# A change to a kernel

A Trainium2 kernel in Tile. Each change is traced through the code before it is run; then its result is given, and at the end why.

## The inputs

From the reference program:

~~~python
kernel_name = 'mk_gnn_preln_d2_gnn_r16_6fbc54'
~~~

The reference program's inputs, by name, type and shape:

~~~text
x: float32 [6250, 64]
src: int32 [200000]
dst: int32 [200000]
edge_attr_16: float32 [200000, 16]
L0_gnn_Wl1: float32 [64, 64]
L0_gnn_Wr1: float32 [64, 64]
L0_gnn_a1: float32 [4, 16]
L0_gnn_b1: float32 [64]
L0_gnn_Wl2: float32 [64, 64]
L0_gnn_Wr2: float32 [64, 64]
L0_gnn_a2: float32 [4, 16]
L0_gnn_b2: float32 [64]
L0_gnn_Wl3: float32 [64, 64]
L0_gnn_Wr3: float32 [64, 64]
L0_gnn_a3: float32 [4, 16]
L0_gnn_b3: float32 [64]
L1_gnn_W_edge: float32 [64, 16]
L1_gnn_b_edge: float32 [64]
L1_gnn_W1: float32 [64, 64]
L1_gnn_b1: float32 [64]
L1_gnn_gamma: float32 [64]
L1_gnn_beta: float32 [64]
L1_gnn_W2: float32 [64, 64]
L1_gnn_b2: float32 [64]
~~~

## The kernel

This version passes the check below. Parts that the changes do not touch are left out, as marked.

~~~python
import math
from contextlib import ExitStack
import concourse.bass as bass
import concourse.tile as tile
from concourse import mybir
from concourse.masks import make_identity
F32 = mybir.dt.float32
BF = mybir.dt.bfloat16
F8 = mybir.dt.float8e4
I32 = mybir.dt.int32
U32 = mybir.dt.uint32
AF = mybir.ActivationFunctionType
ALU = mybir.AluOpType
AX = mybir.AxisListType
ET = mybir.EngineType
P = 128
N = 6250
E = 200000
C = 64
H = 4
O = 16
DE = 16
NB = (N + P - 1) // P
# ... lines 24 to 28 left out
T = 34
WB = 2
# ... lines 31 to 34 left out
QC = [30, 18, 16, 15, 15, 14, 14, 13, 13, 12, 12, 12, 12, 11, 11, 11, 11, 10, 10, 10, 10, 10, 9,
      9, 9, 9, 9, 8, 8, 8, 8, 8, 7, 7, 7, 7, 7, 6, 6, 6, 6, 6, 5, 5, 5, 4, 4, 3, 3]
QX = max(QC)
QM = max(QC[1:])
W = C + H
RW = 3 * W
SX = T + QX
QO = 4
LO = QO + QX
CO = LO + T // 2
R2 = CO + SX // 2 + 1
KB = 15
PG_N = 7
NPG = (T + PG_N - 1) // PG_N
def degree_caps():
# ... lines 50 to 59 left out
    for b in range(NB):
        for k in range(159):
            mu = N * over[k]
            sd = math.sqrt(mu * (1.0 - over[k]))
            if mu < 2e-3 or (b > 0 and mu + 5.0 * sd <= b * P):
                caps.append(k)
                break
    return caps
CAPS = degree_caps()
DMX = max(CAPS)
GROUPS = [(0, 5), (5, 14), (14, 24), (24, 36), (36, NB)]
# ... lines 71 to 82 stand in the diff
for _b in range(NB):
    QOFF.append(QOFF[-1] + QC[_b])
QTOT = QOFF[-1]
def gnn_kernel(tc, a, out, dbg=None):
    with ExitStack() as ctx:
        _gnn(ctx, tc, tc.nc, a, out, dbg)
def _gnn(ctx, tc, nc, a, out, dbg):
    def pool(name, bufs, **kw):
        return ctx.enter_context(tc.tile_pool(name=name, bufs=bufs, **kw))
    PS = bass.MemoryType.PSUM
    dram = pool("dram", 1, space=bass.MemoryType.DRAM)
# ... lines 94 to 99 left out
    def scatter(table, idx, i, group):
        s = nc.gpsimd.indirect_dma_start(
            out=table, out_offset=bass.IndirectOffsetOnAxis(ap=idx, axis=0),
            in_=i, in_offset=None,
        )
        s = getattr(s, "ins", s)
        tc.declare_no_dep(s, group=group, reason="disjoint rows")
        tc.add_to_no_dep_group(group, s)
    tabs = [dram.tile([NP, RW], F32, name=f"tab{l}") for l in range(4)]
    tabv = [t.rearrange("n (k c) -> (n k) c", k=3) for t in tabs]
    xxr = dram.tile([NP, C + W], F32, name="xxr")
    rec_d = dram.tile([NP, 4], I32, name="rec_d")
    cod_d = [dram.tile([P, T + QC[b]], BF, name=f"cod_d{b}") for b in range(NB)]
    ea_d = dram.tile([NB, P, P // 2 * 3 * DE], BF, name="ea_d")
    y1_d = dram.tile([C, NP], F32, name="y1_d")
    h_d = dram.tile([NB, P, C], F32, name="h_d")
    x2_d = dram.tile([NB, P, C], F32, name="x2_d")
    rec2_d = dram.tile([NP, R2], I32, name="rec2_d")
    loc_d = dram.tile([NB, T, P], BF, name="loc_d")
# ... lines 119 to 125 stand in the diff
    nc.vector.tensor_copy(identb, ident)
    epsc = const.tile([P, 1], F32, name="epsc")
    nc.gpsimd.memset(epsc, 1e-5)
    bbc = const.tile([P, 3, C], F32, name="bbc")
    for l in range(3):
        nc.scalar.dma_start(bbc[:, l, :], a[f"L0_gnn_b{l + 1}"].partition_broadcast(P))
    bebc = const.tile([P, C], F32, name="bebc")
    b2bc = const.tile([P, C], F32, name="b2bc")
    nc.scalar.dma_start(bebc, a["L1_gnn_b_edge"].partition_broadcast(P))
    nc.scalar.dma_start(b2bc, a["L1_gnn_b2"].partition_broadcast(P))
    colp = const.tile([C, 5], F32, name="colp")
    for i, n in enumerate(("L1_gnn_b1", "L1_gnn_gamma", "L1_gnn_beta", "L0_gnn_b1", "L0_gnn_b2")):
# ... lines 138 to 143 left out
    rexp = const.tile([T, 2, P], BF, name="rexp")
    ip = const.tile([P, WB], F32, name="ip")
    recS = const.tile([P, NB, 4], I32, name="recS")
    degs = const.tile([P, NB], F32, name="degs")
    rec2 = const.tile([P, NB, 4], I32, name="rec2")
    rptr = const.tile([P, NB], I32, name="rptr")
    wedge = const.tile([6 * DE, C], BF, name="wedge")
# ... lines 151 to 153 left out
    padm = const.tile([P, 1], F32, name="padm")
    padr = const.tile([P, W], F32, name="padr")
    def layer_norm_relu(pl, xin, o, nb, nm):
        st = pl.tile([P, nb, 4], F32, tag="ln_st", name=f"st{nm}")
        sq = pl.tile([P, nb, C], F32, tag="ln_sq", name=f"sq{nm}")
        nc.vector.tensor_reduce(st[:, :, 0], xin, AX.X, ALU.add)
        nc.vector.tensor_scalar(st[:, :, 0], st[:, :, 0], 1.0 / C, None, ALU.mult)
        nc.vector.tensor_tensor(o, xin, st[:, :, 0:1].to_broadcast([P, nb, C]), ALU.subtract)
        nc.vector.tensor_tensor(sq, o, o, ALU.mult)
        nc.vector.tensor_reduce(st[:, :, 1], sq, AX.X, ALU.add)
        nc.scalar.activation(st[:, :, 2], st[:, :, 1], AF.Sqrt, bias=epsc, scale=1.0 / C)
        nc.vector.reciprocal(st[:, :, 3], st[:, :, 2])
        nc.vector.scalar_tensor_tensor(
            o, o, 0.0, st[:, :, 3:4].to_broadcast([P, nb, C]), ALU.max, ALU.mult
        )
    def split(ro, src_ps, tmp):
        rb = ro[:, W:W + 3 * W // 2].bitcast(BF).rearrange("p (s c) -> p s c", s=3)
        nc.scalar.copy(rb[:, 0, :], src_ps)
        nc.scalar.copy(ro[:, 0:W], src_ps)
        nc.vector.tensor_tensor(tmp, ro[:, 0:W], rb[:, 0, :], ALU.subtract)
        nc.scalar.copy(rb[:, 1, :], tmp)
        nc.vector.tensor_tensor(rb[:, 2, :], tmp, rb[:, 1, :], ALU.subtract)
    with ExitStack() as sx:
        sp = sx.enter_context(tc.tile_pool(name="sp", bufs=1))
        sw = sx.enter_context(tc.tile_pool(name="sw", bufs=2))
        pp = sx.enter_context(tc.tile_pool(name="pp", bufs=2, space=PS))
        pk = sx.enter_context(tc.tile_pool(name="pk", bufs=1, space=PS))
        ax = ExitStack()
        sa = ax.enter_context(tc.tile_pool(name="sa", bufs=1))
        saw = ax.enter_context(tc.tile_pool(name="saw", bufs=2))
# ... lines 184 to 201 left out
        iob = sp.tile([P, P], BF, name="iob")
        iof = sp.tile([P, P], F32, name="iof")
        lt = sp.tile([P, P], BF, name="lt")
# ... lines 205 to 227 left out
        nc.vector.tensor_scalar(hd, hd, float(O - 1), None, ALU.is_le)
# ... lines 229 to 350 left out
        def ranks(val, nm, rkp):
            v = sp.tile([P, NB], F32, name=f"rv{nm}")
            nc.vector.tensor_scalar(v, val, float(P - 1), None, ALU.min)
            oh = rkp.tile([P, NB, P], BF, tag="rk_oh", name=f"rk_oh{nm}")
# ... lines 355 to 404 left out
        if True:
# ... lines 406 to 410 left out
            tv = tabs[0].rearrange("(p b) c -> p b c", p=P)
            for b in range(NB):
# ... lines 413 to 416 left out
                po = pt[:, 256:256 + 2 * W]
# ... lines 418 to 453 left out
        for gi, (b0, b1) in enumerate(GROUPS):
            D = -(-CAPS[b0] // 8) * 8
# ... lines 456 to 556 left out
            nc.vector.tensor_scalar(
                picks[:, b0:b1, :], y, (1 << KB) - 1, None, ALU.bitwise_and
# ... lines 559 to 562 left out
        nc.vector.tensor_reduce(L, has_, AX.X, ALU.add)
        nc.vector.tensor_tensor(L, degs, L, ALU.subtract)
# ... lines 565 to 572 left out
        codes = recb[:, :, CO:CO + SX // 2].bitcast(BF)
        at = sb.tile([P, NB, T], I32, name="at")
        nc.vector.tensor_scalar(at, picks, P - 1, None, ALU.bitwise_and)
        nc.vector.tensor_scalar(codes[:, :, 0:T], at, -1.0, None, ALU.add)
        li = sb.tile([P, NB, QX], I32, name="li")
        nc.vector.tensor_copy(li, lv[:, :, 0:QX])
        nc.vector.tensor_scalar(at[:, :, 0:QX], li, P - 1, None, ALU.bitwise_and)
        nc.vector.tensor_scalar(codes[:, :, T:SX], at[:, :, 0:QX], -1.0, None, ALU.add)
        lz = sb.tile([P, NB, QX], I32, name="lz")
        nc.vector.tensor_scalar(lz, li, 0.0, float(N + P), ALU.is_equal, ALU.mult)
        nc.vector.tensor_scalar(li, li, 7, None, ALU.logical_shift_right)
        nc.vector.scalar_tensor_tensor(li, li, -float(P), lz, ALU.add, ALU.add)
        rows(recb[:, :, QO:QO + QX], li, 3.0, sb, [P, NB, QX], "li")
# ... lines 586 to 595 left out
        nc.vector.tensor_tensor(
            picks, picks, wp[:, None, :].to_broadcast([P, NB, T]), ALU.bitwise_xor
        )
        nc.vector.tensor_scalar(picks, picks, 7, None, ALU.logical_shift_right)
        nc.vector.tensor_tensor(recb[:, :, LO:CO].bitcast(BF), picks, none, ALU.add)
        for b in range(NB):
            scatter(rec2_d, rr2[:, b:b + 1], recb[:, b, :], "rec2")
        rs = sb.tile([P, NB, R2], I32, name="rs")
        nc.sync.dma_start(rs, rec2_d.rearrange("(p b) f -> p b f", p=P))
        nc.vector.tensor_copy(rec2, rs[:, :, 0:4])
        nc.vector.tensor_copy(rptr, rs[:, :, R2 - 1])
        for b in range(NB):
            nc.scalar.dma_start(
                cod_d[b], rs[:, b, CO:CO + SX // 2].bitcast(BF)[:, 0:T + QC[b]]
# ... lines 610 to 612 left out
        for b0 in range(0, NB, 8):
            nb = min(8, NB - b0)
            pl_ = pp.tile([T, 8, P], BF, tag="pt", name=f"plo{b0}")
            for b in range(nb):
                nc.tensor.transpose(
                    pl_[:, b, :], rs[:, b0 + b, LO:CO].bitcast(BF), identb
                )
            lo_s = sw.tile([T, 8, P], BF, tag="lo_s", name=f"lo_s{b0}")
            nc.scalar.copy(lo_s[:, :nb, :], pl_[:, :nb, :])
            ms_s = sw.tile([T, 8, P], BF, tag="ms_s", name=f"ms_s{b0}")
# ... lines 623 to 625 left out
            nc.sync.dma_start(loc_d[b0:b0 + nb].rearrange("b t n -> t b n"), lo_s[:, :nb, :])
            nc.sync.dma_start(msk_d[b0:b0 + nb].rearrange("b t n -> t b n"), ms_s[:, :nb, :])
        capr = sb.tile([1, 2, NB], F32, name="capr")
        for i, caps in enumerate((CAPS, QC)):
            b = 0
            while b < NB:
# ... lines 632 to 634 left out
                nc.gpsimd.memset(capr[:, i, b:e], float(caps[b]))
# ... lines 636 to 638 left out
        nc.vector.tensor_tensor(viol[:, 1, :], rec2[0:1, :, 2], capr[:, 1, :], ALU.is_gt)
        flag = sb.tile([1, 1], F32, name="flag")
        nc.vector.tensor_reduce(flag, viol, AX.XY, ALU.add)
        nc.vector.tensor_copy(flagi, flag)
        if dbg is not None:
            nc.sync.dma_start(dbg["rs"], rs)
            nc.sync.dma_start(dbg["recS"], recS)
            nc.sync.dma_start(dbg["flag"], flagi)
# ... lines 647 to 701 stand in the diff
                        ALU.is_equal,
                    )
            def keep_one_hot(i):
                nc.gpsimd.dma_start(
                    oh_d[ORDER[i]], st[i]["oh"].rearrange("p k t n -> p (k t n)")
                )
# ... lines 708 to 714 stand in the diff
                s, b = st[i], ORDER[i]
                for j in range(j0, min(j1, QC[b])):
                    gather(s["gq"][:, j, :], tabv[l], qidx[:, QOFF[b] + j:QOFF[b] + j + 1])
            def own(i):
                s, b = st[i], ORDER[i]
                xg = s["xg"] = wk.tile([P, C + W], F32, tag="xg", name=f"xg{l}_{i}", bufs=5)
                gather(xg, xxr.rearrange("n (k c) -> (n k) c", k=3), rec2[:, b, 1:2])
                nc.sync.dma_start(x_d[b], xg[:, 0:C])
            def pgather(i, k_):
                s = st[i]
                if k_ == 0:
                    s["g"] = gp.tile([P, T, W], F32, tag="g", name=f"g{l}_{i}", bufs=3)
                t0 = k_ * PG_N
                n = min(PG_N, T - t0)
                pp = s["pp"] = pg.tile([P, PG_N, W], F32, tag="pp", name=f"pp{l}_{i}_{k_}")
                for t in range(t0, t0 + n):
                    for k in range(WB):
                        for x in range(3):
                            nc.tensor.matmul(
                                pp[:, t - t0, :], s["oh"][:, k, t, :], tb[:, WL[t] + k, x, :],
                                start=(k == 0 and x == 0), stop=(k == WB - 1 and x == 2),
                            )
                nc.scalar.copy(s["g"][:, t0:t0 + n, :], pp[:, :n, :])
# ... lines 738 to 747 stand in the diff
                )
                nc.vector.tensor_tensor(
                    z[:, T:S, :], s["gq"][:, :q, 0:C], xr.to_broadcast([P, q, C]), ALU.add
                )
                s["lt"] = plt.tile([P, 3, P], F32, tag="lt", name=f"lt{l}_{i}")
                s["pw"] = {}
            def trans(i, gk):
                s, S = st[i], S_(i)
                s0 = gk * 8
                if s0 >= S:
                    return
                n = min(8, S - s0)
                zt = pz.tile([P, 4, P], F32, tag="zt", name=f"zt{l}_{i}_{gk}")
                for k in range((n + 1) // 2):
                    m = min(2, n - 2 * k)
                    nc.tensor.transpose(
                        zt[:m * C, k, :],
                        s["z"][:, s0 + 2 * k:s0 + 2 * k + m, :].rearrange("p s c -> p (s c)"),
                        ident,
                    )
                zr = s[f"zr{gk}"] = wk.tile(
                    [P, 4, P], F32, tag="zr", name=f"zr{l}_{i}_{gk}", bufs=3
                )
                full = n // 2
                if full:
                    nc.scalar.activation(zr[:, :full, :], zt[:, :full, :], AF.Relu)
                if n % 2:
                    nc.scalar.activation(zr[:C, full, :], zt[:C, full, :], AF.Relu)
            def logits(i, gk):
                s, S = st[i], S_(i)
                s0 = gk * 8
                if s0 >= S:
                    return
                n = min(8, S - s0)
                zr, x, j = s[f"zr{gk}"], gk // 4, gk % 4
                if j == 0:
                    w = s["pw"][x] = 32 * ((n + 1) // 2)
                    if x < 2:
                        nc.tensor.matmul(
                            s["lt"][:w, x, :], rexp[:, x, :w], s["mt"], start=True, stop=False
                        )
                for k in range((n + 1) // 2):
                    m = min(2, n - 2 * k)
                    s1 = s0 + 2 * k
                    nc.tensor.matmul(
                        s["lt"][32 * k:32 * k + 32, x, :], abj[:m * C, l, j, :], zr[:m * C, k, :],
                        start=(x == 2 and j == 0), stop=(j == 3 or s1 + 8 >= S),
                        tile_position=(0, 32 * k),
                    )
            def logits_out(i):
                s = st[i]
                lts = s["lts"] = wk.tile([P, 3, P], F32, tag="lts", name=f"lts{l}_{i}", bufs=1)
                ns, nf = len(s["pw"]), sum(v == P for v in s["pw"].values())
                nc.scalar.copy(lts[:, :nf, :], s["lt"][:, :nf, :])
                if nf < ns:
                    w = s["pw"][nf]
                    nc.scalar.copy(lts[:w, nf, :], s["lt"][:w, nf, :])
            def logits_back(i):
                s = st[i]
                s["L"] = pl.tile([P, 3, P], F32, tag="L", name=f"L{l}_{i}")
                for x, w in s["pw"].items():
# ... lines 809 to 823 stand in the diff
                for x in s["pw"]:
                    n = min(32, S - 32 * x)
                    lv = s["L"][:, x, :].rearrange("p (k j c) -> p j k c", k=4, j=4)
                    ev = e[:, 32 * x:32 * x + n, :].rearrange("p s h -> p (s h)")
                    fj, r = n // 8, n % 8
                    parts = []
                    if fj:
                        parts.append((
                            ev[:, :32 * fj].rearrange("p (j k c) -> p j k c", k=4, c=8), lv[:, :fj]
                        ))
                    if r // 2:
                        parts.append((
# ... lines 836 to 840 left out
                    if r % 2:
                        o = 32 * fj + 8 * (r // 2)
                        parts.append((ev[:, o:o + H], lv[:, fj, r // 2, 0:H]))
                    for d, v in parts:
                        nc.vector.tensor_tensor(d, d, v, ALU.add)
                m = s["m"] = wk.tile([P, H], F32, tag="m", name=f"m{l}_{i}")
                nc.vector.tensor_reduce(
                    m, e[:, :S, :].rearrange("p s h -> p h s"), AX.X, ALU.max, negate=True
                )
            def expo(i):
                s, S = st[i], S_(i)
                e = s["e"]
                sm = s["sm"] = wk.tile([P, H], F32, tag="sm", name=f"sm{l}_{i}", bufs=3)
                for h in range(H):
                    nc.scalar.activation(
                        e[:, :S, h], e[:, :S, h], AF.Exp, bias=s["m"][:, h:h + 1], scale=1.0,
                        accum_out=sm[:, h:h + 1],
                    )
            def weigh(i):
                s, S = st[i], S_(i)
                for lo, hi, g in ((0, T, s["g"]), (T, S, s["gq"])):
                    nc.vector.tensor_tensor(
                        s["z"][:, lo:hi, :].rearrange("p s (h o) -> p s h o", h=H),
                        g[:, :hi - lo, 0:C].rearrange("p s (h o) -> p s h o", h=H),
                        s["e"][:, lo:hi, :, None].to_broadcast([P, hi - lo, H, O]), ALU.mult,
                    )
            def total(i):
                s, S = st[i], S_(i)
                s["U"] = wk.tile([P, C], F32, tag="U", name=f"U{l}_{i}")
                nc.vector.tensor_reduce(
                    s["U"], s["z"][:, :S, :].rearrange("p s c -> p c s"), AX.X, ALU.add
                )
            def denom(i, k):
                s = st[i]
                if k == 0:
                    s["qd"] = wk.tile([P, H], F32, tag="qd", name=f"qd{l}_{i}")
# ... lines 877 to 879 left out
            def divide(i):
                s = st[i]
                o = s["o"] = wk.tile([P, C], F32, tag="o", name=f"o{l}_{i}")
                nc.vector.tensor_tensor(
                    o.rearrange("p (h c) -> p h c", h=H),
                    s["U"].rearrange("p (h c) -> p h c", h=H),
                    s["qd"][:, :, None].to_broadcast([P, H, O]), ALU.mult,
                )
            def fin_t(i):
                s = st[i]
                f = s["f"] = pf.tile([P, 512], F32, tag="f", name=f"f{l}_{i}")
                nc.tensor.transpose(f[:C, :P], s["o"], ident)
                s["ht"] = wk.tile([C, P], F32, tag="ht", name=f"ht{l}_{i}")
# ... lines 893 to 900 left out
            def fin_c(i):
                s, b = st[i], ORDER[i]
                po = s["f"][:, 256:256 + 2 * W]
                ro = s["ro"] = ros[i % 3]
                if b == NB - 1:
                    nc.vector.scalar_tensor_tensor(
                        po[:, 0:W], po[:, 0:W], padm, padr, ALU.mult, ALU.add
                    )
                rb = s["rb"] = ro[:, W:W + 3 * W // 2].bitcast(BF).rearrange(
                    "p (s c) -> p s c", s=3
# ... lines 911 to 918 stand in the diff
                s["r1"] = wk.tile([P, W], F32, tag="r1", name=f"r1{l}_{i}")
                nc.vector.tensor_tensor(s["r1"], s["ro"][:, 0:W], s["rb"][:, 0, :], ALU.subtract)
                nc.scalar.copy(s["rb"][:, 1, :], s["r1"])
            def fin_e(i):
                s = st[i]
# ... lines 924 to 966 stand in the diff
            lead = 4
            bigat = ORDER.index(0)
            bigfrom = 8
            bigq = 0
            def pool_work(i):
                nonlocal bigq
                if i < NB and i != bigat:
                    left_tile(i)
                    left(i, 0, QM)
                if i == bigfrom:
                    left_tile(bigat)
                if bigfrom <= i <= bigat:
                    upto = -(-QX * (i - bigfrom + 1) // (bigat - bigfrom + 1))
                    left(bigat, bigq, upto)
# ... lines 981 to 1001 stand in the diff
                for i in range(NB + 4):
                    A, B = i + 2, i + 1
                    if i + 3 < NB:
                        load(i + 3)
                    if i + lead < NB:
                        pool_work(i + lead)
                    if l < 2:
# ... lines 1009 to 1019 stand in the diff
                    do(expo, i)
                    do(pgather, A, 2)
                    do(denom, i - 1, 0)
# ... lines 1023 to 1031 stand in the diff
                    do(trans, B, 2)
                    do(trans, B, 3)
                    do(pgather, A, 3)
# ... lines 1035 to 1042 stand in the diff
                    do(trans, B, 5)
                    if l < 2:
                        do(fin_t, i - 1)
                    do(pgather, A, 4)
                    if l == 0:
                        do(keep_one_hot, A)
                    do(logits, B, 4)
                    do(logits, B, 5)
                    if l < 2:
                        do(fin_p, i - 1)
                    for k in range(6, ng):
                        do(trans, B, k)
                        do(logits, B, k)
# ... lines 1056 to 1061 stand in the diff
        pt = psum.tile([P, 512], F32, tag="pt", name=f"ptg{nm}{b}")
        nc.tensor.transpose(pt[:C, :P], o, ident)
        ht = wk.tile([C, P], F32, tag="ht", name=f"htg{nm}{b}")
        nc.scalar.copy(ht, pt[:C, :P])
        nc.tensor.matmul(pt[:C, 256:256 + P], w1t, ht, start=True, stop=True)
        nc.scalar.activation(
            y1[:, b * P:(b + 1) * P], pt[:C, 256:256 + P], AF.Identity, bias=colp[:, 0:1],
            scale=1.0,
        )
    def tail(wk, big, psum, y1, x2, ids, nm):
# ... lines 1072 to 1081 left out
        nc.vector.tensor_tensor(mv[:, 3:4], colp[:, 2:3], mv[:, 3:4], ALU.subtract)
        for b in range(NB):
# ... lines 1084 to 1087 left out
            po = psum.tile([P, 512], F32, tag="pt", name=f"pof{nm}{b}")
            nc.tensor.matmul(po[:, 0:C], r, w2t, start=True, stop=True)
            o = wk.tile([P, C], F32, tag="o", name=f"of{nm}{b}")
            nc.vector.tensor_tensor(o, po[:, 0:C], x2[:, b, :], ALU.add)
            nc.vector.tensor_tensor(o, o, b2bc, ALU.add)
            scatter(out, ids[:, b, :], o, f"out{nm}")
    srcv = a["src"].rearrange("(k s) -> k s", s=1)
    def src_rows(wk, sl, D, nm):
        hi = wk.tile([P, DMX], I32, tag="hi", name=f"hi{nm}")
        nc.vector.tensor_scalar(hi[:, :D], sl[:, :D], 7, None, ALU.logical_shift_right)
        nc.vector.tensor_scalar(sl[:, :D], sl[:, :D], P - 1, None, ALU.bitwise_and)
        nc.vector.scalar_tensor_tensor(
            sl[:, :D], sl[:, :D], float(NB), hi[:, :D], ALU.mult, ALU.add
        )
        nc.vector.tensor_scalar(sl[:, :D], sl[:, :D], 3.0, None, ALU.mult)
    def gine():
        hf = P // 2
        eav = a["edge_attr_16"]
        with ExitStack() as mx:
            def gpool(name, bufs, **kw):
                return mx.enter_context(tc.tile_pool(name=name, bufs=bufs, **kw))
            one = gpool("oneg", 1)
            gp = gpool("gpg", 2)
            wk = gpool("wkg2", 2)
            pg = gpool("pgg", 2, space=PS)
            pm = gpool("pmg", 3, space=PS)
            pl = gpool("plg", 2, space=PS)
            pf = gpool("pfg", 1, space=PS)
            tb = one.tile([P, NB, 3, C], BF, name="tb3")
            tbv = tabs[3].rearrange("(p b) c -> p b c", p=P)
            for b0 in range(0, NB, 13):
                b1 = min(NB, b0 + 13)
                nc.sync.dma_start(
                    tb[:, b0:b1].rearrange("p b s c -> p b (s c)").bitcast(F32),
                    tbv[:, b0:b1, W:W + 3 * C // 2],
# ... lines 1123 to 1125 left out
            eats = [one.tile([P, TH, 6 * DE], BF, name=f"eat{k}") for k in range(4)]
            ohps = [one.tile([P, TH, 2, SX], BF, name=f"ohp{k}") for k in range(4)]
            for t in eats + ohps:
                nc.gpsimd.memset(t, 0.0)
            st = [dict() for _ in range(NB)]
            def S_(i):
                return T + QC[ORDER[i]]
            def D_(i):
                return min(hf, S_(i))
            def load(i):
                s, b = st[i], ORDER[i]
                s["oh"] = gp.tile([P, WB, T, P], F8, tag="oh", name=f"ohg{i}")
                nc.sync.dma_start(s["oh"].rearrange("p k t n -> p (k t n)"), oh_d[b])
                s["hh"] = wk.tile([P, C], F32, tag="hh", name=f"hh{i}")
                nc.sync.dma_start(s["hh"], h_d[b])
            def attrs(i):
                eg = st[i]["eg"] = gp.tile([P, hf, DE], F32, tag="eg", name=f"eg{i}", bufs=2)
                D = D_(i)
                gather(
                    eg[:, :D, :].rearrange("p d c -> p (d c)"), eav,
                    rptr[:, ORDER[i]:ORDER[i] + 1],
                )
            def attrs_split(i, k):
                s, D = st[i], D_(i)
                eg = s["eg"][:, :D, :]
                if k == 0:
                    s["es"] = gp.tile([P, hf, 3, DE], BF, tag="es", name=f"es{i}", bufs=1)
                es = s["es"][:, :D]
                if k == 0:
                    nc.scalar.copy(es[:, :, 0, :], eg)
                elif k == 1:
                    nc.vector.tensor_tensor(eg, eg, es[:, :, 0, :], ALU.subtract)
                    nc.vector.tensor_copy(es[:, :, 1, :], eg)
                else:
                    nc.vector.tensor_tensor(es[:, :, 2, :], eg, es[:, :, 1, :], ALU.subtract)
                    nc.sync.dma_start(
                        ea_d[ORDER[i], :, 0:3 * DE * D], es.rearrange("p d s c -> p (d s c)")
                    )
            def attrs_read(i, h):
                b, D, S = ORDER[i], D_(i), S_(i)
                e = eats[(NH * i + h) % len(eats)]
                ct = st[i]["ct", h] = gp.tile([P, TH, SX], BF, tag="ct", name=f"ct{i}_{h}", bufs=3)
# ... lines 1168 to 1177 left out
            def expand(i, h):
                S = S_(i)
# ... lines 1180 to 1191 left out
            def permute(i, h, k):
                s, S = st[i], S_(i)
# ... lines 1194 to 1207 left out
            def left(i):
                s, b = st[i], ORDER[i]
                q = QC[b]
                if b == 0:
                    s["gq"] = one.tile([P, QX, C], F32, name="gq0_3")
                else:
                    s["gq"] = gp.tile([P, QM, C], F32, tag="gq", name=f"gq3_{i}", bufs=3)
# ... lines 1215 to 1255 left out
                nc.vector.tensor_tensor(U[:, 0, :], U[:, 0, :], s["hh"], ALU.add)
# ... lines 1257 to 1272 left out
            def do(f, i, *x):
                if 0 <= i < NB:
                    f(i, *x)
# ... lines 1276 to 1303 left out
        with ExitStack() as mx:
            mp = mx.enter_context(tc.tile_pool(name="mp", bufs=1))
            wk = mx.enter_context(tc.tile_pool(name="wkt", bufs=4))
            psum = mx.enter_context(tc.tile_pool(name="psumt", bufs=4, space=PS))
            y1 = mp.tile([C, NP], F32, name="y1")
            x2 = mp.tile([P, NB, C], F32, name="x2")
# ... lines 1310 to 1319 left out
    def general_path():
        with ExitStack() as mx:
            mp = mx.enter_context(tc.tile_pool(name="gmp", bufs=1))
            wk = mx.enter_context(tc.tile_pool(name="wkg", bufs=1))
            psum = mx.enter_context(tc.tile_pool(name="psumg", bufs=2, space=PS))
# ... lines 1325 to 1339 left out
            xg = mp.tile([P, NB, C + W], F32, name="xgg")
# ... lines 1341 to 1355 left out
            S = mp.tile([P, H], F32, name="Sd")
            m = mp.tile([P, H], F32, name="md")
            for l in range(4):
                with tc.For_i(0, NB) as bi:
# ... lines 1360 to 1362 left out
                    if l < 3:
                        nc.vector.tensor_copy(xrb[:, None, :], xg[:, bass.ds(bi, 1), C:2 * C])
                        nc.vector.memset(S, 0.0)
                        nc.vector.memset(m, -BIG)
                    nd = nc.values_load(bmr[0:1, bass.ds(bi, 1)], min_val=1, max_val=E)
                    with tc.For_i(0, nd):
                        nc.vector.tensor_scalar(eposi, epos, float(E), None, ALU.min)
# ... lines 1370 to 1373 left out
                        gather(g, tabv[l], sl[:, 0:1])
                        z = wk.tile([P, C], F32, tag="z", name=f"zd{l}")
                        live = wk.tile([P, 1], F32, tag="live", name=f"lv{l}")
                        nc.vector.tensor_scalar(live, left_, 0.5, None, ALU.is_gt)
                        if l < 3:
# ... lines 1379 to 1382 left out
                            nc.vector.tensor_reduce(
                                e, z.rearrange("p (h o) -> p h o", h=H), AX.X, ALU.add
# ... lines 1385 to 1391 left out
                            nc.vector.tensor_tensor(mo[:, 0, :], m, mn, ALU.subtract)
                            nc.vector.tensor_tensor(mo[:, 1, :], e, mn, ALU.subtract)
                            nc.vector.tensor_copy(m, mn)
                            nc.scalar.activation(mo, mo, AF.Exp)
                            nc.vector.tensor_tensor(S, S, mo[:, 0, :], ALU.mult)
                            nc.vector.tensor_tensor(S, S, mo[:, 1, :], ALU.add)
                            u4 = U.rearrange("p (h o) -> p h o", h=H)
                            g4 = g.rearrange("p (h o) -> p h o", h=H)
                            nc.vector.tensor_tensor(
                                u4, u4, mo[:, 0, :, None].to_broadcast([P, H, O]), ALU.mult
                            )
                            nc.vector.tensor_tensor(
                                g4, g4, mo[:, 1, :, None].to_broadcast([P, H, O]), ALU.mult
                            )
                            nc.vector.tensor_tensor(U, U, g, ALU.add)
                        else:
# ... lines 1408 to 1412 left out
                            nc.scalar.copy(et, pt[:DE, :P])
# ... lines 1414 to 1420 left out
                        nc.vector.tensor_scalar(left_, left_, 1.0, None, ALU.subtract)
                    nc.vector.tensor_copy(uall[:, bass.ds(bi, 1), :], U[:, None, :])
                    if l < 3:
                        nc.vector.tensor_copy(sall[:, bass.ds(bi, 1), :], S[:, None, :])
# ... lines 1425 to 1428 left out
                nc.vector.tensor_tensor(
                    sall, sall, has[:, :, None].to_broadcast([P, NB, H]), ALU.mult
                )
                for b in range(NB):
                    o = wk.tile([P, C], F32, tag="o", name=f"og{l}_{b}")
                    nc.vector.tensor_tensor(
                        o.rearrange("p (h c) -> p h c", h=H),
                        uall[:, b, :].rearrange("p (h c) -> p h c", h=H),
                        sall[:, b, :, None].to_broadcast([P, H, O]), ALU.mult,
                    )
                    nc.vector.tensor_tensor(o, o, bbc[:, l, :], ALU.add)
                    ro = wk.tile([P, RW], F32, tag="ro", name=f"rog{l}_{b}", bufs=2)
                    nc.gpsimd.memset(ro, 0.0)
                    if l < 2:
                        nc.vector.tensor_scalar(o, o, 0.0, None, ALU.max)
                        pt = psum.tile([P, 512], F32, tag="pt", name=f"ptg{l}_{b}")
                        nc.tensor.transpose(pt[:C, :P], o, ident)
                        ht = wk.tile([C, P], F32, tag="ht", name=f"htd{l}_{b}")
                        nc.scalar.copy(ht, pt[:C, :P])
                        po = pt[:, 256:256 + 2 * W]
                        nc.tensor.matmul(po, ht, wide[:, l + 1, :], start=True, stop=True)
                        nc.scalar.copy(ro[:, 0:W], po[:, 0:W])
                        nc.scalar.copy(xg[:, b, C:], po[:, W:])
                    else:
                        nc.vector.tensor_tensor(xg[:, b, 0:C], xg[:, b, 0:C], o, ALU.add)
                        layer_norm_relu(
                            wk, xg[:, b:b + 1, 0:C], xg[:, b:b + 1, C:2 * C], 1, f"g{b}"
                        )
                        nc.vector.tensor_tensor(ro[:, 0:C], xg[:, b, C:2 * C], bebc, ALU.add)
                    scatter(tabv[l + 1], recS[:, b, 3:4], ro, f"g{l + 1}")
            y1 = mp.tile([C, NP], F32, name="y1g")
            for b in range(NB):
                finish_gine(wk, psum, b, uall[:, b, :], xg[:, b, C:2 * C], y1, "g")
# ... lines 1462 to 1469 stand in the diff
_INS = [
    "x", "src", "dst", "edge_attr_16",
    "L0_gnn_Wl1", "L0_gnn_Wr1", "L0_gnn_a1", "L0_gnn_b1",
    "L0_gnn_Wl2", "L0_gnn_Wr2", "L0_gnn_a2", "L0_gnn_b2",
    "L0_gnn_Wl3", "L0_gnn_Wr3", "L0_gnn_a3", "L0_gnn_b3",
    "L1_gnn_W_edge", "L1_gnn_b_edge", "L1_gnn_W1", "L1_gnn_b1",
    "L1_gnn_gamma", "L1_gnn_beta", "L1_gnn_W2", "L1_gnn_b2",
# ... lines 1477 to 1504 left out
~~~

## The check

Each version is built for the chip and then run in the instruction-level simulator with its race detector on. The run must end, and the outputs must be finite and agree with the reference within bounds. A version can fail by a data race, a semaphore race, a deadlock, NaN or inf, wrong values, a read of memory that it has not written, or a refusal by the build. The simulator fills memory that was never written with NaN and refuses most reads of bytes that still belong to an earlier tile. Tile gives a tile its slot at its first write; tiles of one tag take their slots in the order in which the code first writes them, while other ready work may be reordered; a deadlock over slots is found when the kernel is built. The race detector takes semaphore waits and drains, with what follows from them, as order. Queue order serves between TensorE's matmuls and transposes, except in the row-tile case below; on another engine it does not order a compute instruction's write after an earlier compute instruction's read, whatever the distance. It also counts as data races, when nothing orders them, two engines on one PSUM bank and 32-partition quadrant, reads included; two matmuls from different row tiles of one tiling mode into one bank and quadrant; and two Pool instructions in which different Q7 cores both read or both write the same 16 partitions, the cores being counted from each operand's start partition. A wait on an engine's compute instruction covers its earlier compute instructions. Most reads of SBUF or PSUM bytes last written under another tensor's name are refused, padding included.

## Change 1, to the kernel above

~~~diff
--- before.py
+++ after.py
@@ -71,12 +71,12 @@
 OFFS = [0]
 for _c in CAPS:
     OFFS.append(OFFS[-1] + _c)
-ORDER = []
-_rest = list(range(1, NB))
+ORDER = [NB - 1, NB - 2, NB - 3]
+_rest = list(range(1, NB - 3))
 while _rest:
-    ORDER.append(_rest.pop())
+    ORDER.append(_rest.pop(0))
     if _rest:
-        ORDER.append(_rest.pop(0))
+        ORDER.append(_rest.pop())
 BIGPOS = 40
 ORDER.insert(BIGPOS, 0)
 QOFF = [0]
@@ -119,7 +119,7 @@
     msk_d = dram.tile([NB, T, P], BF, name="msk_d")
     oh_d = dram.tile([NB, P, WB * T * P], F8, name="oh_d")
     x_d = dram.tile([NB, P, C], F32, name="x_d")
-    xr_d = [dram.tile([NB, P, W], F32, name=f"xr_d{l}") for l in range(3)]
+    xr_d = [dram.tile([NB, P, C], F32, name=f"xr_d{l}") for l in range(3)]
     ident = const.tile([P, P], F32, name="ident")
     make_identity(nc, ident)
     identb = const.tile([P, P], BF, name="identb")
@@ -647,55 +647,56 @@
             nc.sync.dma_start(dbg["lv"], lv)
     if dbg is not None:
         return
-    def gat_layer(l):
+    def gat_pools(lx):
+        def lpool(name, bufs, **kw):
+            return lx.enter_context(tc.tile_pool(name=name, bufs=bufs, **kw))
+        q = dict(
+            one=lpool("one", 1), gp=lpool("gp", 2), wk=lpool("wk", 2), pg=lpool("pg", 2, space=PS),
+            pz=lpool("pz", 3, space=PS), plt=lpool("plt", 1, space=PS),
+            pl=lpool("pl", 1, space=PS), pf=lpool("pf", 1, space=PS), ros=[],
+        )
+        for k in range(3):
+            r = q["one"].tile([P, RW], F32, name=f"ros{k}")
+            nc.gpsimd.memset(r, 0.0)
+            q["ros"].append(r)
+        return q
+    def gat_layer(l, pools):
         with ExitStack() as lx:
-            def lpool(name, bufs, **kw):
-                return lx.enter_context(tc.tile_pool(name=f"{name}{l}", bufs=bufs, **kw))
-            one = lpool("one", 1)
-            gp = lpool("gp", 2)
-            wk = lpool("wk", 2)
-            pg = lpool("pg", 2, space=PS)
-            pz = lpool("pz", 3, space=PS)
-            plt = lpool("plt", 1, space=PS)
-            pl = lpool("pl", 1, space=PS)
-            pf = lpool("pf", 1, space=PS)
-            tb = one.tile([P, NB, 3, W], BF, name=f"tb{l}")
+            lo_p = lx.enter_context(tc.tile_pool(name=f"own{l}", bufs=1))
+            one, gp, wk, pg, pz, plt, pl, pf, ros = (
+                pools[n] for n in ("one", "gp", "wk", "pg", "pz", "plt", "pl", "pf", "ros")
+            )
             tbv = tabs[l].rearrange("(p b) c -> p b c", p=P)
-            for b0 in range(0, NB, 13):
-                b1 = min(NB, b0 + 13)
-                nc.sync.dma_start(
-                    tb[:, b0:b1].rearrange("p b s c -> p b (s c)").bitcast(F32),
-                    tbv[:, b0:b1, W:W + 3 * W // 2],
-                )
-            ros = []
-            if l < 2:
-                for k in range(3):
-                    r = one.tile([P, RW], F32, name=f"ros{l}_{k}")
-                    nc.gpsimd.memset(r, 0.0)
-                    ros.append(r)
+            tb2 = one.tile([P, NB, 2 * P], BF, tag="tb", name=f"tb{l}")
+            tb = tb2[:, :, 0:3 * W].rearrange("p b (s c) -> p b s c", s=3)
+            def load_table():
+                for b0 in range(NB - 7, -1, -7):
+                    nc.sync.dma_start(
+                        tb2[:, b0:b0 + 7, :].bitcast(F32), tbv[:, b0:b0 + 7, W:W + P]
+                    )
             st = [dict() for _ in range(NB)]
             def S_(i):
                 return T + QC[ORDER[i]]
             def load(i):
                 s, b = st[i], ORDER[i]
                 if l == 0:
-                    s["lb"] = gp.tile([P, T * P], BF, tag="lb", name=f"lb{i}", bufs=1)
+                    s["lb"] = lo_p.tile([P, T * P], BF, tag="lb", name=f"lb{i}")
                     nc.sync.dma_start(
                         s["lb"], loc_d[b].rearrange("t n -> (t n)").partition_broadcast(P)
                     )
                 else:
-                    s["oh"] = gp.tile([P, WB, T, P], F8, tag="oh", name=f"oh{l}_{i}", bufs=3)
+                    s["oh"] = lo_p.tile([P, WB, T, P], F8, tag="oh", name=f"oh{l}_{i}", bufs=2)
                     nc.sync.dma_start(s["oh"].rearrange("p k t n -> p (k t n)"), oh_d[b])
                 s["mt"] = wk.tile([T, P], BF, tag="mt", name=f"mt{l}_{i}", bufs=4)
                 nc.sync.dma_start(s["mt"], msk_d[b])
                 if l > 0:
                     xg = s["xg"] = wk.tile([P, C + W], F32, tag="xg", name=f"xg{l}_{i}", bufs=5)
-                    nc.sync.dma_start(xg[:, C:], xr_d[l][b])
+                    nc.sync.dma_start(xg[:, C:2 * C], xr_d[l][b])
                     if l == 2:
                         nc.sync.dma_start(xg[:, 0:C], x_d[b])
             def one_hot(i):
                 s, b = st[i], ORDER[i]
-                oh = s["oh"] = gp.tile([P, WB, T, P], BF, tag="oh", name=f"oh{l}_{i}")
+                oh = s["oh"] = lo_p.tile([P, WB, T, P], BF, tag="oh", name=f"oh{l}_{i}", bufs=2)
                 for k in range(WB):
                     nc.vector.tensor_scalar(
                         oh[:, k].rearrange("p t n -> p (t n)"), s["lb"], ip[:, k:k + 1], None,
@@ -708,7 +709,7 @@
             def left_tile(i):
                 s, b = st[i], ORDER[i]
                 if b == 0:
-                    s["gq"] = one.tile([P, QX, W], F32, name=f"gq0_{l}")
+                    s["gq"] = one.tile([P, QX, W], F32, tag="gq0", name=f"gq0_{l}")
                 else:
                     s["gq"] = gp.tile([P, QM, W], F32, tag="gq", name=f"gq{l}_{i}", bufs=4)
             def left(i, j0, j1):
@@ -738,10 +739,7 @@
             def add_dst(i):
                 s, S = st[i], S_(i)
                 q = S - T
-                if q > QM:
-                    z = s["z"] = one.tile([P, S, C], F32, name=f"z0_{l}")
-                else:
-                    z = s["z"] = gp.tile([P, T + QM, C], F32, tag="z", name=f"z{l}_{i}", bufs=3)
+                z = s["z"] = gp.tile([P, SX, C], F32, tag="z", name=f"z{l}_{i}", bufs=3)
                 xr = s["xg"][:, None, C:2 * C]
                 nc.vector.tensor_tensor(
                     z[:, :T, :], s["g"][:, :, 0:C], xr.to_broadcast([P, T, C]), ALU.add
@@ -809,15 +807,9 @@
                     nc.tensor.transpose(s["L"][:, x, :w], s["lts"][:w, x, :], ident[:w, :w])
             def lin(i):
                 s, S = st[i], S_(i)
-                q = S - T
-                e = s["e"] = wk.tile([P, T + QX, H], F32, tag="e", name=f"e{l}_{i}")
-                ar = s["xg"][:, None, 2 * C:]
-                nc.vector.tensor_tensor(
-                    e[:, :T, :], s["g"][:, :, C:], ar.to_broadcast([P, T, H]), ALU.add
-                )
-                nc.vector.tensor_tensor(
-                    e[:, T:S, :], s["gq"][:, :q, C:], ar.to_broadcast([P, q, H]), ALU.add
-                )
+                e = s["e"] = wk.tile([P, SX, H], F32, tag="e", name=f"e{l}_{i}")
+                nc.scalar.copy(e[:, :T, :], s["g"][:, :, C:])
+                nc.scalar.copy(e[:, T:S, :], s["gq"][:, :S - T, C:])
             def top(i):
                 s, S = st[i], S_(i)
                 e = s["e"]
@@ -911,8 +903,8 @@
                 )
                 nc.scalar.copy(rb[:, 0, :], po[:, 0:W])
                 nc.scalar.copy(ro[:, 0:W], po[:, 0:W])
-                xn = wk.tile([P, W], F32, tag="xn", name=f"xn{l}_{i}")
-                nc.scalar.copy(xn, po[:, W:])
+                xn = wk.tile([P, C], F32, tag="xn", name=f"xn{l}_{i}")
+                nc.scalar.copy(xn, po[:, W:W + C])
                 nc.sync.dma_start(xr_d[l + 1][b], xn)
             def fin_d(i):
                 s = st[i]
@@ -924,43 +916,81 @@
                 nc.vector.tensor_tensor(s["rb"][:, 2, :], s["r1"], s["rb"][:, 1, :], ALU.subtract)
             def send(i):
                 scatter(tabv[l + 1], rec2[:, ORDER[i], 1:2], st[i]["ro"], f"tab{l + 1}")
-            CH = 7
-            chunk = {}
+            sizes = [6] * 7 + [4, 2, 1]
+            chunk_of = [(c, k) for c, n in enumerate(sizes) for k in range(n)]
+            chunk, pieces = {}, []
             def resid(i):
-                s, c = st[i], i // CH
-                if i % CH == 0:
-                    chunk[c] = gp.tile([P, CH, RW], F32, tag="ch", name=f"ch{c}")
-                    nc.gpsimd.memset(chunk[c], 0.0)
-                if i % CH == 0:
-                    s2 = chunk["x", c] = gp.tile([P, CH, 2, C], F32, tag="ch2", name=f"ch2{c}")
-                x2 = chunk["x", c][:, i % CH, 0, :]
+                s, (c, k) = st[i], chunk_of[i]
+                if k == 0:
+                    chunk[c] = (
+                        lo_p.tile([P, sizes[0], RW], F32, tag="ch", name=f"ch{c}", bufs=2),
+                        lo_p.tile([P, 2, sizes[0], C], F32, tag="ch2", name=f"ch2{c}", bufs=2),
+                    )
+                    nc.gpsimd.memset(chunk[c][0], 0.0)
+                x2 = chunk[c][1][:, 0, k, :]
                 nc.vector.tensor_tensor(x2, s["o"], bbc[:, l, :], ALU.add)
                 nc.vector.tensor_tensor(x2, x2, s["xg"][:, 0:C], ALU.add)
-                if i % CH == CH - 1:
-                    norm(c)
-            def norm(c):
-                t = chunk[c]
-                xh = chunk["x", c]
-                h = xh[:, :, 1, :]
-                layer_norm_relu(gp, xh[:, :, 0, :], h, CH, f"f{c}")
-                nc.vector.tensor_tensor(
-                    t[:, :, 0:C], h, bebc[:, None, :].to_broadcast([P, CH, C]), ALU.add
-                )
-                for k in range(CH):
-                    b = ORDER[c * CH + k]
-                    if b == NB - 1:
-                        nc.vector.tensor_scalar(t[:, k, 0:C], t[:, k, 0:C], padm, None, ALU.mult)
-                    nc.sync.dma_start(x2_d[b], xh[:, k, 0, :])
-                    nc.sync.dma_start(h_d[b], xh[:, k, 1, :])
-                tm = gp.tile([P, CH, C], F32, tag="ln_sq", name=f"tm{c}")
-                tv = t[:, :, W:W + 3 * C // 2].bitcast(BF).rearrange("p b (s c) -> p b s c", s=3)
-                nc.scalar.copy(tv[:, :, 0, :], t[:, :, 0:C])
-                nc.vector.tensor_tensor(tm, t[:, :, 0:C], tv[:, :, 0, :], ALU.subtract)
-                nc.scalar.copy(tv[:, :, 1, :], tm)
-                nc.vector.tensor_tensor(tv[:, :, 2, :], tm, tv[:, :, 1, :], ALU.subtract)
-            def send_chunk(c):
-                for k in range(CH):
-                    scatter(tabv[3], rec2[:, ORDER[c * CH + k], 1:2], chunk[c][:, k, :], "tab3")
+                if k == sizes[c] - 1:
+                    pieces.extend(norm(c, i - k))
+            def norm(c, i0):
+                n = sizes[c]
+                t, xh = chunk[c]
+                x2, h = xh[:, 0, 0:n, :], xh[:, 1, 0:n, :]
+                hb = t[:, 0:n, 0:C]
+                sq = lo_p.tile([P, sizes[0], C], F32, tag="sq", name=f"sq{c}")[:, 0:n, :]
+                v = lo_p.tile([P, 4, sizes[0]], F32, tag="nv", name=f"nv{c}", bufs=2)[:, :, 0:n]
+                sp_ = t[:, 0:n, W:W + 3 * C // 2].bitcast(BF).rearrange(
+                    "p b (s c) -> p b s c", s=3
+                )
+                V = nc.vector
+                def own_rows():
+                    for k in range(n):
+                        b = ORDER[i0 + k]
+                        if b == NB - 1:
+                            V.tensor_scalar(hb[:, k, :], hb[:, k, :], padm, None, ALU.mult)
+                        nc.sync.dma_start(x2_d[b], x2[:, k, :])
+                        nc.sync.dma_start(h_d[b], h[:, k, :])
+                def rows_out():
+                    for k in range(n):
+                        scatter(tabv[3], rec2[:, ORDER[i0 + k], 1:2], t[:, k, :], "tab3")
+                def wide_(u):
+                    return v[:, u, :, None].to_broadcast([P, n, C])
+                yield lambda: V.tensor_reduce(v[:, 0, :], x2, AX.X, ALU.add)
+                yield lambda: V.tensor_scalar(v[:, 0, :], v[:, 0, :], 1.0 / C, None, ALU.mult)
+                yield lambda: V.tensor_tensor(h, x2, wide_(0), ALU.subtract)
+                yield lambda: V.tensor_tensor(sq, h, h, ALU.mult)
+                yield lambda: V.tensor_reduce(v[:, 1, :], sq, AX.X, ALU.add)
+                yield lambda: V.tensor_scalar(
+                    v[:, 1, :], v[:, 1, :], 1.0 / C, 1e-5, ALU.mult, ALU.add
+                )
+                yield lambda: V.tensor_scalar(
+                    v[:, 2, :].bitcast(I32), v[:, 1, :].bitcast(I32), 1, None,
+                    ALU.logical_shift_right,
+                )
+                yield lambda: V.tensor_scalar(
+                    v[:, 2, :].bitcast(I32), v[:, 2, :].bitcast(I32), -1.0, float(0x5F3759DF),
+                    ALU.mult, ALU.add,
+                )
+                yield lambda: V.tensor_scalar(v[:, 1, :], v[:, 1, :], 0.5, None, ALU.mult)
+                for _ in range(4):
+                    yield lambda: V.tensor_tensor(v[:, 3, :], v[:, 2, :], v[:, 2, :], ALU.mult)
+                    yield lambda: V.tensor_tensor(v[:, 3, :], v[:, 3, :], v[:, 1, :], ALU.mult)
+                    yield lambda: V.scalar_tensor_tensor(
+                        v[:, 2, :], v[:, 3, :], 1.5, v[:, 2, :], ALU.subtract, ALU.mult
+                    )
+                yield lambda: V.scalar_tensor_tensor(h, h, 0.0, wide_(2), ALU.max, ALU.mult)
+                yield lambda: V.tensor_tensor(
+                    hb, h, bebc[:, None, :].to_broadcast([P, n, C]), ALU.add
+                )
+                yield own_rows
+                yield lambda: nc.scalar.copy(sp_[:, :, 0, :], hb)
+                yield lambda: V.tensor_tensor(sq, hb, sp_[:, :, 0, :], ALU.subtract)
+                yield lambda: nc.scalar.copy(sp_[:, :, 1, :], sq)
+                yield lambda: V.tensor_tensor(sp_[:, :, 2, :], sq, sp_[:, :, 1, :], ALU.subtract)
+                yield rows_out
+            def some(n):
+                for _ in range(min(n, len(pieces))):
+                    pieces.pop(0)()
             def do(f, i, *x):
                 if 0 <= i < NB:
                     f(i, *x)
@@ -981,21 +1011,27 @@
                     bigq = upto
                 if l == 0 and i < NB:
                     own(i)
+            ng = (SX + 7) // 8
             with tc.manual_schedule(engines={ET.PE, ET.DVE, ET.Activation}):
-                for i in range(3):
+                for i in range(2):
                     load(i)
-                    if l == 0 and i < 2:
+                    if l == 0:
                         one_hot(i)
+                load_table()
+                load(2)
                 for i in range(lead):
                     pool_work(i)
-                for i in range(2):
-                    for k in range(NPG):
-                        pgather(i, k)
-                    if l == 0:
-                        keep_one_hot(i)
+                for k in range(NPG):
+                    pgather(0, k)
                 add_dst(0)
-                ng = (T + QX + 7) // 8
-                for k in range(ng):
+                for k in range(NPG):
+                    pgather(1, k)
+                    trans(0, k)
+                    logits(0, k)
+                if l == 0:
+                    keep_one_hot(0)
+                    keep_one_hot(1)
+                for k in range(NPG, ng):
                     trans(0, k)
                     logits(0, k)
                 logits_out(0)
@@ -1009,11 +1045,12 @@
                         do(send, i - 3)
                     if l == 0:
                         do(one_hot, A)
+                    do(lin, i)
                     do(add_dst, B)
                     do(pgather, A, 0)
                     do(logits_back, i)
-                    do(lin, i)
                     do(top, i)
+                    some(2)
                     do(pgather, A, 1)
                     do(trans, B, 0)
                     do(trans, B, 1)
@@ -1023,9 +1060,11 @@
                     if l < 2:
                         do(fin_d, i - 2)
                     do(total, i - 1)
+                    some(1)
                     do(denom, i - 1, 1)
                     if l < 2:
                         do(fin_e, i - 2)
+                    some(1)
                     do(divide, i - 1)
                     do(logits, B, 0)
                     do(logits, B, 1)
@@ -1035,8 +1074,7 @@
                     do(weigh, i)
                     if l == 2:
                         do(resid, i - 1)
-                        if 0 <= i - 2 < NB and (i - 2) % CH == CH - 1:
-                            send_chunk((i - 2) // CH)
+                    some(2)
                     do(logits, B, 2)
                     do(logits, B, 3)
                     do(trans, B, 4)
@@ -1056,6 +1094,7 @@
                     do(logits_out, B)
                     if l < 2:
                         do(fin_c, i - 1)
+                some(len(pieces))
     def finish_gine(wk, psum, b, agg, hh, y1, nm):
         o = wk.tile([P, C], F32, tag="o", name=f"og{nm}{b}")
         nc.vector.tensor_tensor(o, agg, hh, ALU.add)
@@ -1462,8 +1501,10 @@
             tail(wk, mp, psum, y1, xg[:, :, 0:C], recS[:, :, 0:1], "g")
     over = nc.values_load(flagi, min_val=0, max_val=2 * NB)
     with tc.If(over < 1) as cmp:
-        for l in range(3):
-            gat_layer(l)
+        with ExitStack() as lx:
+            pools = gat_pools(lx)
+            for l in range(3):
+                gat_layer(l, pools)
         gine()
     with cmp.Else():
         general_path()
~~~

### Trace

**Step 1. The hunks.**
- ORDER: starts 48, 47, 46, then alternates low and high; tile 0 is inserted at 40.
- `xr_d`: W to C columns.
- `gat_pools`: one set of pools and three zeroed `ros` tiles for all layers. A per-layer pool `own{l}` holds `lb`, `oh` and the chunk tiles.
- `tb2`: 256 BF per block, tag `tb`, loaded in seven DMAs by `load_table`.
- `gq0` gets a tag; `z` is always `[P, SX, C]` with bufs=3.
- `lin`: drops `ar` and becomes two ScalarE copies.
- `xn`: C columns.
- `resid`/`norm`: chunk sizes `[6] * 7 + [4, 2, 1]`; the norm is a list `pieces`, drained by `some(n)`.
- Prologue reordered, `lin` moved ahead of `add_dst`, `some` calls placed, a final `some(len(pieces))`.

**Step 2. ORDER.** `range(1, 46)` has 45 entries; 3 + 45 + 1 = 49, each block once. For i=0, QC is 3, so S = 37. `trans(0, 4)` then has s0=32, n=5, and gk 5 to 7 return at `if s0 >= S`. `logits_out` gets pw {0:128, 1:96}, so nf=1 and ns=2; both ranges are written before they are copied.

**Step 3. The dropped `ar` and the narrow `xr_d`.** Is the logit still right? `ar` is one value per destination and head, added equally to every slot. `top` takes the max over the slots and `expo` uses `bias=s["m"]`, so a constant cancels in the softmax. Columns 2C onward of `xg` are unwritten for l > 0, but their only printed reader was the removed `ar`. `add_dst` reads C:2C, written by `xg[:, C:2 * C]`.

**Step 4. The table load.** The blocks are 42, 35, ..., 0, which covers 49. The columns are W:W+P = 68:196, inside RW = 204. The matmuls use only 0:204 BF of each 256, so columns 170:196 are copied and never used. For tabs 1 and 2 the source rows come from `ros`, zeroed in full. How columns 170:196 of `tabs[0]` are filled stands in left-out lines, so that stays open.

**Step 5. Space.** At l=0, bytes per partition: `tb` 19992 to 25088 (+5096); the separate `z0` of 16384 goes; `z` goes from 3×13312 to 3×16384 (+9216). The net is −2072. In layer 2 the own pool is `oh` 17408, `ch` 9792, `ch2` 6144, `sq` 1536 and a little for `nv`, below layer 0's 8704 + 34816. PSUM stays 2+3+1+1+1 = 8 banks, the count the Trainium skill gives per partition (PSUM page).

**Step 6. `oh` with bufs=2 for l > 0.** Does `load(2)` block the prologue? It needs `oh` 0 released by `pgather(0, *)`, which needs `load_table`, issued before it. In the loop, `load(i+3)` needs the slot of i+1, whose `pgather` was emitted one trip earlier (A = i+2). No cycle.

**Step 7. The norm arithmetic.** The shift and the integer subtraction through fp32 give a rough reciprocal-root seed. Each round computes (0.5·v·y² − 1.5)·y, which flips the sign; four rounds restore it. The epsilon is added first. The values hold.

**Step 8. The pieces, counted.** 9 up to the 0.5 scaling, 12 for the rounds (21), `h` 22, `hb` 23, `own_rows` 24, then copy, subtract, copy, subtract 25 to 28, `rows_out` 29. Each loop trip drains 2 + 1 + 1 before `resid` and 2 after it, 6 in all.

For a six-tile chunk: 2 after the last `resid`, then 6 a trip. Five trips later 32 have been possible, so 29 are gone before the next chunk completes. Chunks 0 to 6 each complete on an empty list.

**Step 9. The short chunks at the end.** `ch` and `ch2` have bufs=2, so chunk c takes the slot of chunk c−2 at its first write. Is chunk c−2 always finished in the code by then?
- `resid(41)` completes chunk 6: 29, after `some(2)` 27.
- Tiles 42, 43, 44: 21, 15, 9.
- Tile 45: 4 drained, 5 left; `resid(45)` completes chunk 7, 34; then 32.
- Tile 46: 4 drained, 28 left, all of chunk 7. Chunk 8 begins here and needs chunk 6's slot. Chunk 6 is fully emitted, by one piece of margin. Then 26.
- Tile 47: 22 left; `resid(47)` completes chunk 8, 51; then 49.
- Tile 48: 4 drained, 45 left: 16 of chunk 7 and 29 of chunk 8. `resid(48)` begins chunk 9, which needs chunk 7's slot.

So 13 pieces of chunk 7 are emitted and pieces 14 to 29 are not. Among the missing are `h` (`V.scalar_tensor_tensor(h, h, 0.0, wide_(2), ...)`), `hb`, `own_rows` and `rows_out`, all of which access chunk 7's `ch` or `ch2`.

**Step 10. Can the slot come free another way?** The first write of chunk 9's `ch2` is `nc.vector.tensor_tensor(x2, s["o"], bbc[:, l, :], ALU.add)` in `resid(48)`, on VectorE. It needs chunk 7's `ch2` released, and the release depends on all accessors, the later VectorE piece 22 included. `tc.manual_schedule(engines={ET.PE, ET.DVE, ET.Activation})` holds VectorE in code order, so piece 22 stands behind `resid(48)`. Each waits on the other. The other slot holds chunk 8, which has no piece emitted yet.

The `ch` memset on Pool meets the same wall: it waits for chunk 7's `rows_out`, which needs VectorE results after `resid(48)`. Reordering Pool does not help. The final `some(len(pieces))` comes still later.

**Step 11. Remaining places.** `sq` (bufs=1) and `nv` are first written inside the pieces, in first-in order, so each predecessor is emitted in full. `tb`, `gq`, `z` and `ros` across layers: every old accessor stands in the earlier layer's code, so the order goes forward. `e` is written by ScalarE and updated by VectorE later in the same trip, a dependency that Tile tracks.

**Step 12. Weighing.** The open point in step 4 touches only columns that no matmul reads. The cycle of steps 9 and 10 is set by printed counts and a fixed VectorE order, holds on every schedule, and is met while the kernel is built. The forecast is a deadlock over the `ch2`/`ch` slots at chunk 9 in layer 2.

Verdict before the run: it deadlocks (chance of passing: 4 in 100).

### Result

The version deadlocked.

~~~text
DeadlockException: Deadlock detected!
Tile hh2_58777 (needed by I-58778, InstDMACopy from kernel.py::1179) is waiting for a slot of tag 'hh' of pool 'wkg2' (bufs=2); all of that tag's slots are held by hh0_58194, hh1_58336.
Tile ch9_57946 (needed by I-57948, InstMemset from kernel.py::929) is waiting for a slot of tag 'ch' of pool 'own2' (bufs=2); all of that tag's slots are held by ch7_56686, ch8_57862.
Tile ch29_57947 (needed by I-57949, InstTensorTensor from kernel.py::931) is waiting for a slot of tag 'ch2' of pool 'own2' (bufs=2); all of that tag's slots are held by ch27_56687, ch28_57863.
If the tiles on a line above must be live at the same time, raise bufs= for their tag or give some of them another tag.
  line 1542, in kernel: with tile.TileContext(nc) as tc:
~~~

## Trying a fix

Steps 9 and 10 found it: `ch9` and `ch29` are chunk 9's two tiles, blocked in `own2` by chunk 7; `hh2` likely waits downstream. A repair can emit chunk 7's last 16 pieces before chunk 9's first write; draining there needs no space, unlike a third buffer.

~~~diff
--- before.py
+++ after.py
@@ -923,4 +923,5 @@
                 s, (c, k) = st[i], chunk_of[i]
                 if k == 0:
+                    some(len(pieces) - 29)
                     chunk[c] = (
                         lo_p.tile([P, sizes[0], RW], F32, tag="ch", name=f"ch{c}", bufs=2),
~~~

Each chunk adds 29 pieces, so keeping at most 29 leaves only the previous chunk queued. At `resid(48)` 45 - 29 = 16 run, ending with chunk 7's `rows_out`; at `resid(46)` 28 - 29 is negative and nothing runs. The drained pieces use no tile written later, and space is unchanged. The remaining risk is a fault that the deadlock hid, such as unwritten padding in `tabs[0]` or wrong values; that outweighs any risk in the drain itself. Chance of passing: 84 in 100.

The patched version passed the check.

The run confirms the cause: with one added drain the build finishes and the check passes; the patched version was not run on a chip. The patch cures the fault. It gives up the spacing of 16 pieces, which now stand before tile 48's residual add, and keeps the rest of the change. `bufs=3` on `ch` and `ch2` is another place to mend, untested. The reading of `hh2` stays likely.

## Why change 1 failed

The deciding rule is in the check's text: a tile takes its slot at its first write, in code order for tiles of one tag. That write waits for every access to the slot's old tile, so none of those accesses may stand behind the write on an engine held in code order, or depend on work that does.

Before the change the lines were protected because `norm(c)` ran whole as soon as a chunk of 7 filled, and `send_chunk` followed one trip later, long before the slot came round again.

On a chip. The build stops while the instructions are being ordered, so no program exists and nothing reaches a chip.

The trace in hindsight. Steps 8 to 10 decided it and hold: the count of the pieces, the run of the list over tiles 41 to 48, and VectorE held in code order. The `hh2` line was not foreseen.

Step 4 rested on left-out lines for columns 170:196 of `tabs[0]`. The patched version keeps every other part of the change and passed, which settles that doubt for the simulator, and with it the dropped `ar`, the fourfold root iteration and the `oh` slots.

To carry over. Where work on rotating tiles is cut into pieces drained at a fixed rate, count the backlog wherever a chunk begins, the short last ones included: no access to the tile whose slot is reused may stand behind the new tile's first write on an engine held in code order, or depend on work that does. Emitting all of those accesses before that write is one sure way.
